# A change to a kernel

A Trainium2 kernel in raw Bass for eight cores. Each change is traced through the code before it is run; then its result is given, and at the end why.

## The inputs

The reference program's inputs, by name, type and shape, before any split over the cores:

~~~text
L0_attn_x: float32 [8, 4096, 1024]
L0_attn_bv_q: float32 [16, 64]
L0_attn_bv_k: float32 [16, 64]
L0_attn_bv_v: float32 [16, 64]
L0_ffn_w_gate: int32 [3072, 1024]
L0_ffn_w_up: int32 [3072, 1024]
L0_ffn_w_down: int32 [1024, 3072]
L1_attn_W_qkv: float32 [1024, 3072]
L1_attn_b_qkv: float32 [3072]
L1_attn_ln_w: float32 [1024]
L1_attn_ln_b: float32 [1024]
L1_ffn_packed_weight: int32 [262144]
L1_ffn_weight_scale: float32 [1]
L1_ffn_bias: float32 [1024]
~~~

## The kernel

This version passes the check below. Parts that the changes do not touch are left out, as marked.

~~~python
import numpy as np
import concourse.bass as bass
import concourse.mybir as mybir
import concourse.bass_utils as bass_utils
from contextlib import ExitStack
F32 = mybir.dt.float32
BF16 = mybir.dt.bfloat16
I32 = mybir.dt.int32
AF = mybir.ActivationFunctionType
ALU = mybir.AluOpType
AX = mybir.AxisListType
T = 4096
D = 1024
NB = 8
NH = 24
EPS = 1e-5
NF = 3
BANKS = 7
LOADS = 60
L_WD, L_QK, L_V, L_WT = 24, 48, 52, 56
TILES = 44
LAST = NB - 1
LEAD = 0.06
AHEAD = (0.06,)*8
CHUNKS = 8
ATS = 6
GROUP = 1
WRING = 5
JOBS = 8
SW = (128, 256, 384, 384, 256, 128)
SO = (0, 128, 384, 768, 1152, 1408)
BANDS = [(j, 128 * max(j - 2, 0), SW[j]) for j in range(6)]
HALVES = [(0, 0, 128), (1, 0, 256), (2, 0, 256), (3, 128, 128), (2, 256, 128), (3, 256, 256),
          (4, 256, 256), (5, 384, 128)]
def attention_visits(b):
# ... lines 36 to 44 left out
    def sums(group):
        items = [("av", b, first + 4 * j + k) for j in group for k in range(4)]
        if (group[-1] + 1) % (b + 1) == 0:
            items.append(("oe", b, group[-1] // (b + 1)))
        return items, 0.2 + 0.9 * len(group)
    for r in range(4 * n):
        c, p = divmod(2 * r, n)
        items, time = [], 0.0
        if r in due:
            items, time = sums(due[r])
        behind = 6 if b else 4
        if 2 * r > behind and (2 * r - behind) % n == 0:
            items.append(("ot", b, (2 * r - behind) // n - 1))
            time += 0.5
        if r == 0 and b < 2:
            items.append(("qs", b, 0))
        if p == n - 2 and (c < 7 or 0 < b < LAST):
            items.append(("qs", b, c + 1) if c < 7 else ("qs", b + 1, 0))
        g = first + 2 * r
        both = width(p) + width(p + 1)
        items += [("qk", b, g), ("qk", b, g + 1)]
        if r == 0 and b > 1:
            items.append(("ot", b - 1, 7))
        out.append((time + 0.1 + 0.23 * both, 0.4 + 0.8 * both, items))
    last = sums(due[4 * n + 1])[0] + ([("ot", b, 7)] if b in (0, LAST) else [])
    return out + [(0.0, 0.0, [("ot", b, 6)] + last if n == 4 else last)]
def attention_items(b):
    return [(scored / 2, item) if item[0] == "qk" else (0.0, item)
            for _, scored, items in attention_visits(b) for item in items]
def norm_items(stage, b):
    a, f, t = "a" + stage, "b" + stage, "t" + stage
    order = [(a, 0), (a, 1), (f, 0), (a, 2), (f, 1), (t, 0), (a, 3), (f, 2), (t, 1), (f, 3), (t, 2),
             (t, 3)]
    return [(1.2, (kind, b, i)) for kind, i in order]
def dense_items(b):
    out = []
    for h in range(NH):
        out += [(1.8, ("g", b, h)), (1.8, ("u", b, h))]
    if b == LAST:
        return out
    beside = dict(enumerate((("a2", 0), ("a2", 1), ("b2", 0), ("b2", 1), ("t2", 0), ("t2", 1)), 14))
    for n in range(24):
        out.append((1.8, ("y", b, n)))
        if n in beside:
            kind, i = beside[n]
            out.append((0.2, (kind, b, i)))
    for kind, i in (("a2", 2), ("a2", 3), ("b2", 2), ("b2", 3), ("t2", 2), ("t2", 3)):
        out.append((1.4, (kind, b, i)))
    out += [(1.8, ("q", b, o)) for o in range(8)]
    out.append((1.8, ("r", b, 0)))
    out += [(1.8, ("v", b, i)) for i in range(8)]
    js = range(6) if b else range(2, 6)
    out += [(0.9, ("s", b, j)) for j in js]
    return out
def last_items():
    b = LAST
    half = lambda g: ([("q", b, 8 * g + o) for o in range(8)] + [("r", b, g)])
    v = lambda i: [("v", b, i), ("v", b, 4 + i)]
    values = lambda g: [("v", b, 4 * h + 2 * g + k) for h in (0, 1) for k in (0, 1)]
    sums = lambda i: [("o", b, 2 * i), ("o", b, 2 * i + 1), ("ap", b, i)]
    chain = lambda i: [("bp", b, i), ("a3", b, i), ("b3", b, i), ("c3", b, i)]
    turn = lambda i: [("t3", b, i)]
    rows = lambda i: [("z", b, i), ("z", b, 4 + i), ("st", b, i)]
    y = lambda lo, hi: [("y", b, n) for n in range(lo, hi)]
    norm = lambda i: [("a2", b, i), ("a2", b, i + 1), ("b2", b, i), ("b2", b, i + 1)]
    t2 = lambda i: [("t2", b, i), ("t2", b, i + 1)]
    s = lambda *js: [("s", b, j) for j in js]
    return (y(0, 13) + norm(0) + y(13, 16) + t2(0) + half(0) + s(0, 1, 2) + v(0) + sums(0)
            + y(16, 20) + chain(0) + y(20, 24) + norm(2) + v(1) + s(3) + sums(1) + turn(0) + rows(0) + t2(2) + half(1) + chain(1)
            + s(4, 5, 6) + v(2) + sums(2) + turn(1) + s(7) + v(3) + sums(3) + [("bp", b, 2)] + rows(1) + [("a3", b, 2), ("bp", b, 3), ("b3", b, 2), ("c3", b, 2), ("a3", b, 3)]
            + turn(2) + [("b3", b, 3), ("c3", b, 3)] + rows(2) + turn(3) + rows(3))
def late_items(b):
    out = []
    for s in range(8):
        if s < 4:
            out += [(1.0, ("o", b, 2 * s)), (1.0, ("o", b, 2 * s + 1))]
        if 2 <= s < 6:
            out.append((1.5, ("b3", b, s - 2)))
        if 3 <= s < 7:
            out.append((1.0, ("t3", b, s - 3)))
        if 1 <= s < 5:
            out.append((1.5, ("bp", b, s - 1)))
        if 2 <= s < 6:
            out.append((1.0, ("c3", b, s - 2)))
        if 1 <= s < 5:
            out.append((1.5, ("a3", b, s - 1)))
        if s < 4:
            out.append((1.0, ("ap", b, s)))
        if 3 <= s < 7:
            out.append((1.0, ("z", b, s - 3)))
    for i in range(4):
        out += [(1.0, ("z", b, 4 + i)), (0.0, ("st", b, i))]
    return out
def prep_items(b):
    out = [("xl", b, i) for i in range(4)] if b != 1 else []
    for kind, i in (("pa", 0), ("pa", 1), ("pb", 0), ("pa", 2), ("pb", 1), ("pt", 0), ("pa", 3),
                    ("pb", 2), ("pt", 1), ("pb", 3), ("pt", 2), ("pt", 3)):
        out.append((kind, b, i))
    return out + [("ks", b, 0)]
def merged(*streams):
    return [item for _, item in merged_at(*streams)]
def merged_at(*streams):
    out = []
    for s, (lo, hi, items) in enumerate(streams):
        total, done = sum(cost for cost, _ in items) or 1.0, 0.0
        for n, (cost, item) in enumerate(items):
            out.append((lo + (hi - lo) * done / total, s, n, item))
            done += cost
    return [(at, item) for at, *_, item in sorted(out)]
def tensor_time(kind, b, i):
    if kind in ("a1", "b1", "t1") or kind in ("a2", "b2", "t2") and i > 1:
        return 1.0
    if kind == "s":
        return 9 * (BANDS if b < LAST else HALVES)[i][2] / 2300
    if kind in ("q", "r") and b == LAST:
        return 0.9
    if kind == "ot":
        return 0.5
    return {"pt": 0.5, "t1": 0.5, "t2": 0.5, "t3": 0.5, "pr": 1.8, "pc": 4.0, "g": 1.8, "u": 1.8,
            "y": 1.8, "q": 1.8, "r": 1.8, "v": 1.8, "o": 0.65, "z": 1.8}.get(kind, 0.0)
def placed(rest, visits):
    total = sum(tensor_time(*item) for item in rest)
    after = list(zip(visits, visits[1:]))
    gaps = lambda pace: [max(0.0, pace * one[1] - two[0]) for one, two in after]
    low, high = 0.0, 1000.0
    for _ in range(60):
        pace = (low + high) / 2
        low, high = (pace, high) if sum(gaps(pace)) < total else (low, pace)
    out, due, time = [], 0.0, 0.0
    rest = [(item, tensor_time(*item)) for item in rest]
    for (_, _, items), gap in zip(visits, gaps(pace) + [0.0]):
        while rest:
            item, cost = rest[0]
            whole = item[0] not in SPLIT or cost < tensor_time(*item)
            if time + cost * (0.5 if whole else 0.75) < due:
                time += cost
                out.append(rest.pop(0)[0])
            elif not whole and time + cost / 4 < due:
                time += cost / 2
                out.append(("h" + item[0], *item[1:]))
                rest[0] = (item, cost / 2)
            else:
                break
        out += items
        due += gap
    return out + [item for item, _ in rest]
def order():
    spread = lambda items: [(1.0, i) for i in items]
    product = [(1.8, ("pr", 0, n)) for n in range(16)] + [(4.0, ("pc", 0, 0))]
    seq = prep_items(0)[:4] + [("fa", 0, 0)] + prep_items(0)[4:]
    seq += [("w0", 0, 0), ("rc", 0, 0)] + [("wx", 0, n) for n in range(6)]
    seq += merged((0.0, 1.0, attention_items(0)), (0.9, 1.7, product), (1.001, 1.5, norm_items("1", 0)),
                  (1.3, 1.75, spread(prep_items(1))))
    streams = [(1.03, 1.35, spread([("wx", 0, n) for n in range(6, 12)])),
               (1.12, 1.28, spread([("tu", 0, i) for i in range(2)])),
               (1.46, 1.54, spread([("tu", 0, i) for i in range(2, 4)]))]
    for b in range(NB):
        if b > 1:
            start = b - AHEAD[b - 1]
            streams.append((start - 0.45, start - 0.12, spread(prep_items(b))))
        if b:
            streams.append((b + 1 - LEAD + 0.002, b + 1.002, norm_items("1", b)))
        streams.append((b + 1, b + 2 if b < LAST else b + 1.57, dense_items(b)))
        streams.append((b + 2, b + (2.36 if b < LAST - 1 else 2.5), late_items(b) if b < LAST else spread(last_items())))
    rest = merged_at(*streams)
    for b in range(1, NB):
        lo, hi = 1.12 if b == 1 else b - AHEAD[b - 1], b + 1 - AHEAD[b]
        part = [item for at, item in rest if lo <= at < hi]
        seq += [item for at, item in rest if at < lo] if b == 1 else []
        seq += placed(part, attention_visits(b))
    return seq + [item for at, item in rest if at >= hi]
USES_BANK = ("pt", "ot", "pr", "pc", "t1", "g", "u", "t2", "q", "r", "v", "s", "o", "t3", "z")
SPLIT = ("g", "u", "y", "q", "v", "z")
HALF = tuple("h" + kind for kind in SPLIT)
NORMS = ("pa", "a1", "a2", "ap", "a3")
def loads_of(kind, b, i):
    if kind in ("g", "u"):
        return [LOADS * b + i]
    if b == LAST and kind == "q" and i > 7:
        return [LOADS * NB + (i - 8) // 2]
    if b == LAST and kind in ("v", "z") and i % 4:
        first = LOADS * NB + (4 if i % 4 == 1 else 8) + 8 * (kind == "z") + 2 * (i // 4)
        return [first, first + 1]
    if kind == "q":
        return [LOADS * b + L_QK + i // 2]
    if kind == "y":
        return [LOADS * b + L_WD + i]
    if kind in ("v", "z"):
        first = {"v": L_V + 2 * (i // 4), "z": L_WT + 2 * (i // 4)}[kind]
        return [LOADS * b + first, LOADS * b + first + 1]
    return []
class Use:
    def __init__(self, bank, turn):
        self.bank, self.turn, self.number = bank, turn, None
class Load:
    def __init__(self, which):
        self.which, self.slot, self.before, self.turn, self.last = which, None, None, 0, None
        self.stored = 0
        n = which % LOADS
        if which >= LOADS * NB:
            n = n % 4 + (L_QK if n < 4 else L_V if n < 12 else L_WT)
        self.n = n
        self.tile = (n if n < L_WD else L_WD + (n - L_WD) % 12 if n < L_QK else
                     None if n < L_V else n - 16)
        b = which // LOADS
        last = 1 + n % 2 if n < L_WD else 0
        again = n >= L_WT or L_WD <= n < L_V
        self.converts = b <= last and not again
        self.stores = b == last and not again
class Plan:
    def __init__(self):
        base = order()
        self.step, self.unit_end = [], []
        for b in range(NB):
            for c in range(8):
                for p in range(4 * b + 4):
                    self.step.append((b, c, p))
                self.unit_end.append(len(self.step) - 1)
        nchunks = len(self.step) // 4
        self.use, self.job, self.load = {}, {}, {}
        place = {item: n for n, item in enumerate(base)}
        left, turns, held, n = [-1] * BANKS, [0] * BANKS, [], 0
        scored = max(place[item] for item in base if item[0] == "qk")
        self.slice = {}
        def take(item):
            banks = BANKS if item[1] == LAST and place[item[0:3]] > scored + 8 else NF
            bank = min((k for k in range(banks) if k not in held), key=lambda k: left[k])
            self.use[item] = Use(bank, turns[bank])
            left[bank], turns[bank] = place[item[0:3]], turns[bank] + 1
            return bank
        for item in base:
            kind, b, i = item
            if kind in HALF and kind != "hy":
                assert not held
                take((kind[1:], b, i))
            if kind in USES_BANK:
                if item not in self.use:
                    take(item)
                self.use[item].number = n
                n += 1
            if kind in ("y", "hy") and i % 6 == 0 and not held:
                held = [take(("y", b, i, 0))]
                held.append(take(("y", b, i, 1)))
            if kind == "hy" and i % 6 == 5:
                self.use["y", b, i - 5, 0].number, n = n, n + 1
            if kind == "y":
                if i % 6 == 5:
                    first, second = (self.use["y", b, i - 5, k] for k in (0, 1))
                    if first.number is None:
                        first.number, n = n, n + 1
                    second.number = n
                    for k in (0, 1):
                        left[held[k]] = place[item]
                    held = []
                self.slice[item] = n
                n += 1
            if item[0] in NORMS:
                self.job[item] = len(self.job)
            for one in loads_of(*item):
                self.load.setdefault(one, Load(one)).last = item
        free = [None] * WRING
        turns = {}
        for one in self.load.values():
            one.slot = min(range(WRING), key=lambda s: -1 if free[s] is None else place[free[s].last])
            one.before, free[one.slot] = free[one.slot], one
            turns[one.slot, one.converts] = one.turn = turns.get((one.slot, one.converts), 0) + 1
            if one.stores:
                turns[one.slot] = one.stored = turns.get(one.slot, 0) + 1
        for b in range(NB - 1):
            assert all(place["c3", b, k] < place["u", b + 1, 4 * u] for k, u in enumerate((2, 4, 5)))
            assert b > NB - 4 or place["ks", b + 2, 0] < place["o", b, 6] < place["c3", b, 3] < place["pt", b + 3, 0]
            assert place["o", b, 7] < place["u", b + 1, 13]
            assert place["v", b, 7] < place["t3", b, 0] < place["z", b, 7] < place["t2", b + 1, 0]
            assert place["u", b, NH - 1] < place["t1", b + 1, 0]
        jobs = list(self.job)
        for n in range(JOBS, len(jobs)):
            kind, b, i = jobs[n - JOBS]
            kind = {"pa": "pb", "ap": "bp"}.get(kind, "b" + kind[1])
            assert place[kind, b, i] < place[jobs[n]]
        self.converted = {one.tile: one for one in self.load.values() if one.stores}
        todo = list(self.load.values())
        self.seq = []
        chunk, summed, stored, at = CHUNKS, -1, -1, -1
        for item in base:
            if item[0] == "w0":
                while todo[0].before is None:
                    self.seq.append(("wl", 0, todo.pop(0).which))
# ... lines 332 to 340 left out
            while (chunk < nchunks and self.step[4 * chunk][0] <= stored
                   and (chunk < 2 * CHUNKS or summed >= 4 * (chunk - CHUNKS) + 3)):
                self.seq.append(("cl", 0, chunk))
                chunk += 1
            while todo and todo[0].before and at >= place[todo[0].before.last]:
                self.seq.append(("wl", 0, todo.pop(0).which))
    def t_use(self, k):
        return self.use["t" + "12"[k // 4 % 2], k // 8, k % 4].number
class Prog:
    def __init__(self, nc, es):
        self.nc, self.es, self.plan = nc, es, Plan()
        ein = lambda name, shape, dt: nc.dram_tensor(name, shape, dt, kind="ExternalInput").ap()
        mid = lambda name, shape, dt: nc.dram_tensor(name, shape, dt, kind="Internal").ap()
        self.XIN = ein("XIN", [T, D], F32)
        self.XOUT = nc.dram_tensor("XOUT", [T, D], F32, kind="ExternalOutput").ap()
# ... lines 356 to 360 left out
        self.pk = ein("pk", [128, 2048], I32)
        cols = dict(bvq=8, bvk=8, bvv=8, bq=8, bk=8, wsc=1, bv=D, lnw=D, lnb=D, bias=D)
        self.ncols = 6
        self.cin = {n: ein(n, [128, w], F32) for n, w in cols.items()}
# ... lines 365 to 367 left out
        sb = lambda name, shape, dt: es.enter_context(nc.sbuf_tensor(name, shape, dt))
# ... lines 369 to 373 left out
        self.half = sb("half", [128, 1], F32)
        self.b2 = [sb(f"b2{n}", [128, 8, 2], BF16) for n in "qk"]
        self.cq = sb("cq", [128, 8], F32)
        self.wtk = sb("wtk", [128, 8], BF16)
# ... lines 378 to 399 left out
        self.kl = sb("kl", [128, 8, 6 * 128], BF16)
# ... lines 401 to 405 left out
        kl = self.kl.ap().rearrange("p c k -> p (c k)")
# ... lines 407 to 410 left out
        klf = self.kl.ap().rearrange("p c k -> p (c k)")
        self.wk_at = [self.h[:, n * 2048:(n + 1) * 2048] for n in range(4)]
        self.wq_at = [vl[:, n * 2048:(n + 1) * 2048] for n in range(3)] + [klf[:, 4096:6144]]
        self.st6 = [sb(f"st6{i}", [128, 12], F32) for i in range(JOBS)]
        self.mv = [sb(f"mv{i}", [128, 2], F32) for i in range(JOBS)]
# ... lines 416 to 422 left out
        ps = lambda name, shape, dt: es.enter_context(nc.psum_tensor(name, shape, dt))
        self.S = [ps(f"S{i}", [128, 2, 512], F32) for i in range(2)]
        self.O = ps("O", [128, 512], F32)
        self.F = [ps(f"F{i}", [128, 512], F32) for i in range(NF)]
        self.Fb = [f.bitcast(BF16)[:] for f in self.F]
        for S in self.S:
# ... lines 429 to 431 left out
        sem = lambda n: es.enter_context(nc.semaphore(n))
        self.ld, self.io, self.msk, self.sgn, self.scl = map(sem, "ld io msk sgn scl".split())
        self.ldr = sem("ldr")
        self.al, self.b2d, self.pcd, self.pce = map(sem, "al b2d pcd pce".split())
        self.ast = sem("ast")
        self.tun, self.tst = sem("tun"), [sem(f"tst{i}") for i in range(2)]
# ... lines 438 to 445 left out
        self.kvs, self.ost = sem("kvs"), sem("ost")
        self.pf = sem("pf")
        self.fr = [sem(f"fr{i}") for i in range(BANKS)]
        self.qs, self.qk, self.sa, self.mk, self.av, self.oe = map(sem, "qs qk sa mk av oe".split())
# ... lines 450 to 453 left out
    def values(self, b):
        return self.vkl if b == 1 else self.vst[:]
    def keys_stored(self, e, b):
        e.wait_ge(*((self.kss, 16 * (b + 1)) if b < 2 else (self.kvs, 16 * (b - 1))))
    def values_stored(self, e, b):
        e.wait_ge(*((self.vst0, 16 * (b + 1)) if b < 2 else (self.kvt, 16 * (b - 1))))
    def keys(self, b):
        return self.hk if b == 1 else self.kst[:] if b else self.fq[:]
    def banded(self, b, i):
        return [(j, SO[j] + 128 * (i - max(j - 2, 0))) for j in (i, i + 1, i + 2) if b or j > 1]
    def masked(self, b, s0, n):
        if b == LAST:
            return self.fq[:].rearrange("p c k -> p (c k)")[:, s0:s0 + n]
        return self.h[:, 6656 + s0:6656 + s0 + n]
    def centred(self, n):
        if n // 4 == LAST:
            row = self.x[(LAST + 1) % 3]
            return row[:, n % 4, :], row.bitcast(I32)[:, n % 4, :]
        if n % 4 == 3:
            kst = self.kst[:].rearrange("p c k -> p (c k)")
            return kst.bitcast(F32)[:, 0:1024], kst.bitcast(I32)[:, 0:1024]
        z0 = (2048, 4096, 5120)[n % 4]
        return self.hf[:, z0:z0 + 1024], self.hi[:, z0:z0 + 1024]
def wait(e, sem, value):
    if value > 0:
        e.wait_ge(sem, value)
def wait_free(e, G, u):
    wait(e, G.fr[u.bank], u.turn)
def wait_freed(e, G, item):
    u = G.plan.use[item]
    e.wait_ge(G.fr[u.bank], u.turn + 1)
def wait_filled(e, G, item):
    number = G.plan.slice[item] if item[0] == "y" else G.plan.use[item].number
    e.wait_ge(G.pf, number + 1)
def wait_weights(e, G, load):
    one = G.plan.load[load]
    e.wait_ge((G.wc if one.converts else G.wl)[one.slot], 16 * one.turn)
def wait_slot(e, G, one):
    if one.before is not None:
        wait_filled(e, G, one.before.last)
        if one.before.stores:
            e.wait_ge(G.wst[one.slot], 16 * one.before.stored)
def sync_program(G, e):
    P = G.plan
    back, names = set(), list(G.cin)
    for kind, b, i in P.seq:
# ... lines 500 to 513 left out
        elif kind == "ks" and b > 1:
            for n in range(4):
                wait_freed(e, G, ("pt", b, n))
            e.dma_start(out=G.kvd[:, b, :, 0:512].rearrange("c p k -> p c k"),
                        in_=G.keys(b)).then_inc(G.kvs, 16)
# ... lines 519 to 526 left out
        elif kind == "tu":
            e.wait_ge(G.tun, 8 * (i + 1))
            e.dma_start(out=G.wb[TILES - 4 + i], in_=G.unpacked[i % 2]).then_inc(G.tst[i % 2], 16)
        elif kind == "pr" and i == 15:
            for n in range(16):
                wait_freed(e, G, ("pr", 0, n))
            for m in range(4):
                e.dma_start(out=G.ad[m], in_=G.aout[:, 2 * m:2 * m + 2].rearrange("p t n j -> p (t n j)")
# ... lines 535 to 565 left out
def gpsimd_program(G, e):
    P = G.plan
    def rstd(item):
        J = P.job[item]
        e.wait_ge(G.la, J + 1)
        e.tensor_tensor(out=G.rs[J % JOBS][:], in0=G.ve[J % JOBS][:], in1=G.half[:],
                        op=ALU.pow).then_inc(G.lp, 1)
    def convert(one):
        wait_slot(e, G, one)
        n = one.tile
        src = G.wgu[n] if n < 24 else G.wv[n - 36]
        e.dma_start(out=G.w[one.slot][:], in_=src).then_inc(G.wc[one.slot], 16)
# ... lines 578 to 581 left out
    for item in P.seq:
        kind, b, i = item
        if kind in NORMS:
            rstd(item)
        elif kind == "b2":
            if b == 0 and i == 0:
                e.wait_ge(G.ldr, 80)
# ... lines 589 to 597 left out
        elif kind == "fa":
            for n in range(4):
                e.wait_ge(G.xl[n], 16)
            for n in range(4):
                e.dma_start(out=G.wk_at[n], in_=G.wkt[n]).then_inc(G.al, 16)
                e.dma_start(out=G.wq_at[n], in_=G.wqt[n]).then_inc(G.al, 16)
            for n in range(4):
                e.dma_start(out=G.x[1][:, n, :], in_=G.XIN[(4 + n) * 128:(5 + n) * 128, :]
                            ).then_inc(G.x1l[n], 16)
        elif kind == "ks" and b < 2:
# ... lines 608 to 610 left out
            for n in range(4):
                wait_freed(e, G, ("pt", b, n))
            e.dma_start(out=G.kvd[:, b, :, 0:512].rearrange("c p k -> p c k"),
                        in_=G.keys(b)).then_inc(G.kss, 16)
# ... lines 615 to 620 left out
def scalar_program(G, a):
    P = G.plan
    def attend(b, g):
        _, c, p = P.step[g]
        n = 512 - 128 * p if p < 4 else 512
        a.wait_ge(G.qk, g + 1)
        wait(a, G.av, g - ATS + 1)
        a.activation(out=G.at[g % ATS][:, :, 0:n], in_=G.S[g % 2][:, :, 0:n], func=AF.Sigmoid,
                     scale=0.5).then_inc(G.sa, 1)
# ... lines 630 to 633 left out
    for item in P.seq:
        kind, b, i = item
# ... lines 636 to 638 left out
        if kind == "b3" and b == LAST:
            J = P.job["a3", b, i]
# ... lines 641 to 643 left out
            continue
        if kind not in ("pr", "g", "q", "r", "o") and (kind != "t3" or b < LAST):
            continue
        u = P.use[item]
        F, freed = G.F[u.bank], G.fr[u.bank]
        a.wait_ge(G.pf, u.number + 1)
        if kind == "pr":
            n, t0 = i // 2, i % 2 * 4
            a.activation(out=G.aout[:, t0:t0 + 4, n, :], in_=F[:].rearrange("p (t j) -> p t j", t=4),
                         func=AF.Copy).then_inc(freed, 1)
        elif kind == "g":
            if i > 1 or b:
                wait_freed(a, G, ("u", b if i > 1 else b - 1, (i - 2) % NH))
            a.activation(out=G.sg[i % 2][:], in_=F[:], func=AF.Sigmoid,
                         scale=1.0 / 127.0).then_inc(G.sd, 1)
        elif kind == "q":
# ... lines 660 to 666 left out
            a.activation(out=G.h[:, o * 512 + lo:o * 512 + lo + n], in_=F[:, 0:n], func=AF.Identity,
                         bias=G.cq[:, o:o + 1], scale=1.0 / 512.0).then_inc(freed, 1)
        elif kind == "t3":
            a.activation(out=G.fm[:, :, i * 128:(i + 1) * 128],
                         in_=G.Fb[u.bank][:, 0:1024].rearrange("p (c k) -> p c k", c=8), func=AF.Copy
# ... lines 672 to 686 left out
def tensor_program(G, t):
    P = G.plan
    def scores(b, g):
# ... lines 690 to 697 left out
        for h in (0, 1):
            r = slice(64 * h, 64 * h + 64)
            mm = t.matmul(G.S[g % 2][:, h, 0:512 - q0], keys[r, p % 4 * 128:p % 4 * 128 + 128],
                          Q[r, q0:512], start=True, stop=True)
        mm.then_inc(G.qk, 1)
    def sums(b, g):
        _, c, p = P.step[g]
# ... lines 705 to 713 left out
        for h in (0, 1):
            mm = t.matmul(G.O[64 * h:64 * h + 64, q0:512], values[:, 64 * h:64 * h + 64],
                          G.at[g % ATS][:, h, 0:512 - q0], start=p == 0, stop=p == 4 * b + 3,
                          tile_position=(0, 64 * h))
        mm.then_inc(G.av, 1)
    def turn_bf16(part, u):
        for c in range(8):
            mm = t.transpose(G.Fb[u.bank][:, c * 128:(c + 1) * 128], part(c), G.idb[:])
        mm.then_inc(G.pf, 1)
    def turn_f32(src, u):
        for i in range(4):
            mm = t.transpose(G.F[u.bank][:, i * 128:(i + 1) * 128], src[:, i * 128:(i + 1) * 128],
                             G.idf[:])
        mm.then_inc(G.pf, 1)
    def weights(load):
        return G.w[P.load[load].slot]
    def features(load, w0, u, part):
        for dc in part:
            mm = t.matmul(G.F[u.bank][:], weights(load)[:, w0 + dc * 128:w0 + dc * 128 + 128],
                          G.fq[:, dc, :], start=dc == 0, stop=dc == 7)
        if dc == 7:
            mm.then_inc(G.pf, 1)
    def token_rows(tile, loads, u, part):
        for dc in part:
            if dc % 4 == 0:
                wait_weights(t, G, loads[dc // 4])
            mm = t.matmul(G.F[u.bank][:], tile(dc),
                          weights(loads[dc // 4])[:, dc % 4 * 512:dc % 4 * 512 + 512],
                          start=dc == 0, stop=dc == 7)
        if dc == 7:
            mm.then_inc(G.pf, 1)
    def down(b, n, part):
        load = LOADS * b + L_WD + n
        wait_weights(t, G, load)
        for k in [p // 4 for p in part[::4]]:
            u, i = P.use["y", b, n - n % 6, k], 2 * (n // 12) + k
            if n % 6 == 0:
                wait_free(t, G, u)
            for j in range(4):
                h0 = (n % 6 * 4 + j) * 512 + i * 128
                mm = t.matmul(G.F[u.bank][:], G.h[:, h0:h0 + 128],
                              weights(load)[:, j * 512:j * 512 + 512],
                              start=n % 6 == 0 and j == 0, stop=n % 6 == 5 and j == 3)
            if k or n % 6 == 5:
                mm.then_inc(G.pf, 1)
    def turned(b, dc):
        k0 = 4 * b % 6 * 128
        if k0 <= 256:
            return ((G.kl[:, dc, k0:k0 + 512], 0, 512),)
        return ((G.kl[:, dc, 512:768], 0, 256), (G.kl[:, dc, 0:256], 256, 512))
    def product(n, u):
        it, jh = divmod(n, 2)
        for oc in range(8):
            wq, wk = G.wq_at[it // 2], G.wk_at[oc // 2]
            w0, k0 = (it % 2 * 8 + oc) * 128, oc % 2 * 1024 + jh * 512
            mm = t.matmul(G.F[u.bank][:], wq[:, w0:w0 + 128], wk[:, k0:k0 + 512], start=oc == 0,
                          stop=oc == 7)
        mm.then_inc(G.pf, 1)
    def bias_products(u):
        bq, bk = G.b2
        F = G.F[u.bank]
        for n in range(8):
            for oc in range(8):
                k0 = oc % 2 * 1024 + n * 128
                t.matmul(F[:, 2 * n:2 * n + 2], G.wk_at[oc // 2][:, k0:k0 + 128], bq[:, oc, :],
                         start=oc == 0, stop=oc == 7)
            for oc in range(8):
                w0 = (n % 2 * 8 + oc) * 128
                t.matmul(F[:, 16 + 2 * n:18 + 2 * n], G.wq_at[n // 2][:, w0:w0 + 128], bk[:, oc, :],
                         start=oc == 0, stop=oc == 7)
        for n in range(16):
            mm = t.matmul(F[0:1, 32:34], bq[:, n // 2, n % 2:n % 2 + 1], bk[:, n // 2, :],
                          start=n == 0, stop=n == 15)
        mm.then_inc(G.pf, 1)
    def scored(b, load, half, w0, u, part):
        for dc in part:
            for keys, lo, hi in turned(b, dc) if half is None else ((turned(b, dc)[half][0], 0, 256),):
                mm = t.matmul(G.F[u.bank][:, lo:hi], weights(load)[:, w0 + dc * 128:w0 + dc * 128 + 128],
                              keys, start=dc == 0 and lo == 0, stop=dc == 7 and hi == (512 if half is None
                                                                                       else 256))
        if dc == 7:
            mm.then_inc(G.pf, 1)
    def row(b, half, u):
        for dc in range(8):
            for keys, lo, hi in turned(b, dc) if half is None else ((turned(b, dc)[half][0], 0, 256),):
                mm = t.matmul(G.F[u.bank][0:1, lo:hi], G.wtk[:, dc:dc + 1], keys, start=dc == 0 and lo == 0,
                              stop=dc == 7 and hi == (512 if half is None else 256))
        mm.then_inc(G.pf, 1)
    def band_scores(b, i, u):
        j, q0, width = (BANDS if b < LAST else HALVES)[i]
        k0 = (4 * b - 2 + j) % 6 * 128
        for dc in range(8):
            mm = t.matmul(G.F[u.bank][:, 0:width], G.kl[:, dc, k0:k0 + 128],
                          G.h[:, dc * 512 + q0:dc * 512 + q0 + width], start=dc == 0, stop=False)
        mm = t.matmul(G.F[u.bank][:, 0:width], G.ones[:], G.srow[:, q0:q0 + width], start=False,
                      stop=True)
        mm.then_inc(G.pf, 1)
    def band_sums(b, i, half, u):
        tiles = G.banded(b, i)
        for n, (j, s0) in enumerate(tiles):
            mm = t.matmul(G.F[u.bank][:], G.masked(b, s0, 128),
                          G.vl[:, (4 * b - 2 + j) % 6, half * 512:half * 512 + 512], start=n == 0,
                          stop=n == len(tiles) - 1)
        mm.then_inc(G.pf, 1)
    t.wait_ge(G.msk, 9)
    begun = None
    for item in P.seq:
        kind, b, i = item
        part = range(8)
        if kind in HALF:
            kind, part, begun = kind[1:], range(4), (kind[1:], b, i)
        elif item == begun:
            part, begun = range(4, 8), None
        if kind == "qk":
            scores(b, i)
        elif kind == "av":
            sums(b, i)
        elif kind == "y":
            if i < 6 and part[0] == 0:
                wait_freed(t, G, ("u", b, 4 * i + 3))
            down(b, i, part)
        if kind not in USES_BANK:
            continue
        u, loads = P.use[kind, b, i], loads_of(kind, b, i)
        if kind == "pt":
            t.wait_ge(G.vb, 4 * b + i + 1)
            wait_free(t, G, u)
            turn_bf16(lambda c: G.values(b)[:, c, i, :], u)
        elif kind in ("t1", "t2"):
            k = 8 * b + 4 * (kind == "t2") + i
            t.wait_ge(G.xb, k + 1)
            wait_free(t, G, u)
            turn_bf16(lambda c: G.xnt[k % 2][:, c * 128:(c + 1) * 128], u)
        elif kind == "t3":
            t.wait_ge(G.qb, 4 * b + i + 1)
            wait_free(t, G, u)
            turn_bf16(lambda c: G.xq[i % 2][:, c * 128:(c + 1) * 128], u)
        elif kind == "ot":
            t.wait_ge(G.oe, 8 * b + i + 1)
            wait_free(t, G, u)
            turn_f32(G.of[i % 2], u)
        elif kind in ("g", "u"):
            if part[0] == 0:
                if kind == "g" and i == 0:
                    for n in range(4):
                        wait_freed(t, G, ("t1", b, n))
                wait_weights(t, G, loads[0])
                wait_free(t, G, u)
            features(loads[0], 1024 * (kind == "u"), u, part)
        elif kind == "pr":
            if i == 0:
                t.wait_ge(G.al, 128)
            wait_free(t, G, u)
            product(i, u)
        elif kind == "pc":
            t.wait_ge(G.b2d, 4)
            wait_free(t, G, u)
            bias_products(u)
        elif kind == "r":
            wait_free(t, G, u)
            row(b, i if b == LAST else None, u)
        elif kind == "q":
            if part[0] == 0:
                if i % 8 == 0:
                    for n in range(4) if b < LAST else (i // 4, i // 4 + 1):
                        wait_freed(t, G, ("t2", b, n))
                wait_weights(t, G, loads[0])
                wait_free(t, G, u)
            scored(b, loads[0], i // 8 if b == LAST else None, 1024 * (i % 2), u, part)
        elif kind == "v":
            if part[0] == 0:
                wait_free(t, G, u)
            k0 = (4 * b + i % 4) % 6 * 128
            token_rows(lambda dc: G.kl[:, dc, k0:k0 + 128], loads, u, part)
        elif kind == "s":
            half = i // 4 if b == LAST else 0
            wait_freed(t, G, ("q", b, 8 * half + 7))
            wait_freed(t, G, ("r", b, half))
            wait_free(t, G, u)
            band_scores(b, i, u)
        elif kind == "o":
            if b < LAST:
                wait_freed(t, G, ("v", b, 7))
                wait_freed(t, G, ("s", b, i // 2 + 2))
            else:
                wait_freed(t, G, ("v", b, 4 + i // 2))
                wait_freed(t, G, ("s", b, (2, 3, 6, 7)[i // 2]))
            wait_free(t, G, u)
            band_sums(b, i // 2, i % 2, u)
        elif kind == "z":
            if part[0] == 0:
                wait_freed(t, G, ("t3", b, i % 4))
                wait_free(t, G, u)
            k0 = i % 4 * 128
            token_rows(lambda dc: G.fm[:, dc, k0:k0 + 128], loads, u, part)
def vector_program(G, v):
    P = G.plan
    con = G.con
    def statistics(item, row):
        J = P.job[item]
        st, mv = G.st6[J % JOBS], G.mv[J % JOBS]
        v.bn_stats(out=st[:, 0:6], in_=row[:, 0:512])
        v.bn_stats(out=st[:, 6:12], in_=row[:, 512:1024]).then_inc(G.ls, 1)
        v.wait_ge(G.ls, J + 1)
        v.bn_aggr(out=mv[:], in_=st[:]).then_inc(G.lv, 1)
        v.wait_ge(G.lv, J + 1)
        v.tensor_scalar(out=G.ve[J % JOBS][:], in0=mv[:, 1:2], scalar1=EPS, scalar2=None,
                        op0=ALU.add).then_inc(G.la, 1)
    def normalise(item, out, row, done):
        J = P.job[item]
        v.wait_ge(G.lp, J + 1)
        v.tensor_scalar(out=out, in0=row, scalar1=G.mv[J % JOBS][:, 0:1], scalar2=G.rs[J % JOBS][:],
                        op0=ALU.subtract, op1=ALU.mult).then_inc(done, 1)
    def scale(b, i):
        n, J = 4 * b + i, P.job["a3", b, i]
        mean, rs = G.mv[J % JOBS][:, 0:1], G.rs[J % JOBS][:]
# ... lines 930 to 950 left out
    def clip(b, i):
# ... lines 952 to 959 left out
        if n > 1:
            wait_filled(v, G, ("t3", (n - 2) // 4, (n - 2) % 4))
        v.tensor_scalar(out=G.xq[n % 2][:], in0=zi, scalar1=127.0, scalar2=None,
                        op0=ALU.min).then_inc(G.qb, 1)
    def wait_filled_tile(k):
        if k > 1:
            v.wait_ge(G.pf, P.t_use(k - 2) + 1)
    def unpack(n):
        half, g = divmod(n, 2)
# ... lines 969 to 996 left out
    for item in P.seq:
        kind, b, i = item
# ... lines 999 to 1011 left out
        elif kind == "qs":
            if b == 0 and i == 0:
# ... lines 1014 to 1016 left out
                for n in (0, 1):
                    two, one = G.b2[n], con["b" + "qk"[n]]
                    v.tensor_copy(out=two[:, :, 0], in_=one[:]).then_inc(G.b2d, 1)
                    v.wait_ge(G.b2d, 2 * n + 1)
                    v.tensor_tensor(out=two[:, :, 1], in0=one[:], in1=two[:, :, 0],
                                    op=ALU.subtract).then_inc(G.b2d, 1)
                v.wait_ge(G.scl, 1)
            g = 4 * (8 * sum(range(1, b + 1)) + i * (b + 1))
            if b:
                v.wait_ge(G.cl[g // 4 % CHUNKS], 16 * (g // 4 // CHUNKS))
            elif i == 0:
                for n in range(4):
                    wait_freed(v, G, ("pt", 0, n))
            if 8 * b + i > 1:
                v.wait_ge(G.qk, P.unit_end[8 * b + i - 2] + 1)
# ... lines 1032 to 1039 left out
        elif kind == "oe":
# ... lines 1041 to 1044 left out
            v.tensor_scalar(out=G.of[i % 2][:], in0=G.O[:], scalar1=con["bvv"][:, i:i + 1],
                            scalar2=None, op0=ALU.mult).then_inc(G.oe, 1)
        elif kind == "a1":
            wait_freed(v, G, ("ot", b, 7))
            statistics(item, x[:, i, :])
        elif kind == "a2":
            wait_freed(v, G, ("y", b, 12 * (i // 2) + 6, i % 2))
            statistics(item, x[:, i, :])
        elif kind in ("b1", "b2"):
            k = 8 * b + 4 * (kind == "b2") + i
            wait_filled_tile(k)
            normalise(("a" + kind[1], b, i), G.xnt[k % 2][:], x[:, i, :], G.xb)
# ... lines 1057 to 1077 left out
        elif kind == "y" and i % 6 == 5:
            for k in (0, 1):
                u = P.use["y", b, i - 5, k]
                part = x[:, 2 * (i // 12) + k, i // 6 % 2 * 512:i // 6 % 2 * 512 + 512]
                v.wait_ge(G.pf, u.number + 1)
                v.scalar_tensor_tensor(out=part, in0=G.F[u.bank][:], scalar=1.0 / 127.0, in1=part,
                                       op0=ALU.mult, op1=ALU.add).then_inc(G.fr[u.bank], 1)
        if kind not in USES_BANK or kind in ("pr", "q", "r", "o") or kind == "t3" and b == LAST:
            continue
        u = P.use[item]
        F, Fb, freed = G.F[u.bank], G.Fb[u.bank], G.fr[u.bank]
        v.wait_ge(G.pf, u.number + 1)
        if kind == "pt":
            if b > 2:
                G.keys_stored(v, b - 1)
            v.tensor_copy(out=G.keys(b)[:, :, i * 128:(i + 1) * 128],
                          in_=Fb[:, 0:1024].rearrange("p (c k) -> p c k", c=8)).then_inc(freed, 1)
        elif kind in ("t1", "t2", "t3"):
            fm, k0 = G.fq if kind == "t1" else G.fm, i * 128
            if kind == "t2":
                fm, k0 = G.kl, (4 * b + i) % 6 * 128
                if b == 0 and i == 0:
                    v.wait_ge(G.tst[0], 32)
                    v.wait_ge(G.tst[1], 32)
            if kind == "t1" and b == i == 0:
                G.keys_stored(v, 0)
            v.tensor_copy(out=fm[:, :, k0:k0 + 128],
                          in_=Fb[:, 0:1024].rearrange("p (c k) -> p c k", c=8)).then_inc(freed, 1)
        elif kind == "pc":
            one = lambda n: F[:, n:n + 16].rearrange("p (c k) -> p c k", k=2)
            v.tensor_copy(out=G.cq[:], in_=one(0)[:, :, 0]).then_inc(G.pcd, 1)
# ... lines 1109 to 1153 left out
_NC = []
def _get_nc():
    if not _NC:
        nc = bass.Bass("TRN2", target_bir_lowering=False, dynamic_dma_scratch_size=8192)
        with ExitStack() as es:
            G = Prog(nc, es)
# ... lines 1160 to 1167 left out
def _stage_consts(inputs):
# ... lines 1169 to 1190 left out
    b = g("L1_attn_b_qkv")
    c["bq"], c["bk"], c["bv"] = cols(b[:1024]), cols(b[1024:2048]), rows(b[2048:])
    c["lnw"], c["lnb"] = rows(g("L1_attn_ln_w")), rows(g("L1_attn_ln_b"))
    c["bias"] = rows(g("L1_ffn_bias"))
# ... lines 1195 to 1197 left out
def kernel(**inputs):
    x = np.asarray(inputs["L0_attn_x"]).astype(np.float32)
    consts = _stage_consts(inputs)
    nc = _get_nc()
    in_maps = [dict(consts, XIN=np.ascontiguousarray(x[b])) for b in range(8)]
    res = bass_utils.run_bass_kernel_spmd(nc, in_maps, core_ids=list(range(8)))
    return np.stack([np.asarray(res.results[b]["XOUT"]) for b in range(8)], axis=0).astype(np.float32)
~~~

## The check

Each version is built for the chip and then run in the instruction-level simulator with its race detector on. The run must end, and the outputs must be finite and agree with the reference within bounds. A version can fail by a data race, a semaphore race, a deadlock, NaN or inf, wrong values, a read of memory that it has not written, or a refusal by the build. The simulator fills memory that was never written with NaN and refuses most reads of bytes that still belong to an earlier tile. The race detector takes semaphore waits and drains, with what follows from them, as order. Queue order serves between TensorE's matmuls and transposes, except in the row-tile case below; on another engine it does not order a compute instruction's write after an earlier compute instruction's read, whatever the distance. It also counts as data races, when nothing orders them, two engines on one PSUM bank and 32-partition quadrant, reads included; two matmuls from different row tiles of one tiling mode into one bank and quadrant; and two Pool instructions in which different Q7 cores both read or both write the same 16 partitions, the cores being counted from each operand's start partition. A wait on an engine's compute instruction covers its earlier compute instructions. Most reads of SBUF or PSUM bytes last written under another tensor's name are refused, padding included.

## Change 1, to the kernel above

~~~diff
--- before.py
+++ after.py
@@ -88,11 +88,12 @@
         if n in beside:
             kind, i = beside[n]
             out.append((0.2, (kind, b, i)))
-    for kind, i in (("a2", 2), ("a2", 3), ("b2", 2), ("b2", 3), ("t2", 2), ("t2", 3)):
-        out.append((1.4, (kind, b, i)))
+    out += [(0.7, (kind, b, i)) for kind, i in (("a2", 2), ("a2", 3), ("b2", 2), ("b2", 3))]
+    out += [(1.8, ("v", b, i)) for i in range(2)]
+    out += [(0.7, ("t2", b, i)) for i in (2, 3)]
+    out += [(1.8, ("v", b, i)) for i in range(2, 7)]
     out += [(1.8, ("q", b, o)) for o in range(8)]
-    out.append((1.8, ("r", b, 0)))
-    out += [(1.8, ("v", b, i)) for i in range(8)]
+    out += [(1.8, ("r", b, 0)), (1.8, ("v", b, 7))]
     js = range(6) if b else range(2, 6)
     out += [(0.9, ("s", b, j)) for j in js]
     return out
@@ -152,15 +153,17 @@
             done += cost
     return [(at, item) for at, *_, item in sorted(out)]
 def tensor_time(kind, b, i):
-    if kind in ("a1", "b1", "t1") or kind in ("a2", "b2", "t2") and i > 1:
+    if kind in ("a1", "b1", "t1"):
         return 1.0
+    if kind in ("a2", "b2", "t2") and i > 1:
+        return 0.2
     if kind == "s":
         return 9 * (BANDS if b < LAST else HALVES)[i][2] / 2300
     if kind in ("q", "r") and b == LAST:
         return 0.9
     if kind == "ot":
         return 0.5
-    return {"pt": 0.5, "t1": 0.5, "t2": 0.5, "t3": 0.5, "pr": 1.8, "pc": 4.0, "g": 1.8, "u": 1.8,
+    return {"pt": 0.5, "t1": 0.5, "t2": 0.5, "t3": 0.5, "pr": 1.8, "px": 0.5, "pc": 0.5, "g": 1.8, "u": 1.8,
             "y": 1.8, "q": 1.8, "r": 1.8, "v": 1.8, "o": 0.65, "z": 1.8}.get(kind, 0.0)
 def placed(rest, visits):
     total = sum(tensor_time(*item) for item in rest)
@@ -190,7 +193,9 @@
     return out + [item for item, _ in rest]
 def order():
     spread = lambda items: [(1.0, i) for i in items]
-    product = [(1.8, ("pr", 0, n)) for n in range(16)] + [(4.0, ("pc", 0, 0))]
+    product = [(1.8, ("pr", 0, n)) for n in range(8)]
+    for n in range(8):
+        product += [(1.8, ("pr", 0, 8 + n)), (0.5, ("px", 0, n) if n < 7 else ("pc", 0, 0))]
     seq = prep_items(0)[:4] + [("fa", 0, 0)] + prep_items(0)[4:]
     seq += [("w0", 0, 0), ("rc", 0, 0)] + [("wx", 0, n) for n in range(6)]
     seq += merged((0.0, 1.0, attention_items(0)), (0.9, 1.7, product), (1.001, 1.5, norm_items("1", 0)),
@@ -282,6 +287,10 @@
                     take(item)
                 self.use[item].number = n
                 n += 1
+            if kind == "px" and i == 0:
+                held = [take(("pc", 0, 0))]
+            if kind == "pc":
+                held = []
             if kind in ("y", "hy") and i % 6 == 0 and not held:
                 held = [take(("y", b, i, 0))]
                 held.append(take(("y", b, i, 1)))
@@ -769,22 +778,22 @@
             mm = t.matmul(G.F[u.bank][:], wq[:, w0:w0 + 128], wk[:, k0:k0 + 512], start=oc == 0,
                           stop=oc == 7)
         mm.then_inc(G.pf, 1)
-    def bias_products(u):
+    def bias_products(n, u):
         bq, bk = G.b2
         F = G.F[u.bank]
-        for n in range(8):
-            for oc in range(8):
-                k0 = oc % 2 * 1024 + n * 128
-                t.matmul(F[:, 2 * n:2 * n + 2], G.wk_at[oc // 2][:, k0:k0 + 128], bq[:, oc, :],
-                         start=oc == 0, stop=oc == 7)
-            for oc in range(8):
-                w0 = (n % 2 * 8 + oc) * 128
-                t.matmul(F[:, 16 + 2 * n:18 + 2 * n], G.wq_at[n // 2][:, w0:w0 + 128], bk[:, oc, :],
-                         start=oc == 0, stop=oc == 7)
-        for n in range(16):
-            mm = t.matmul(F[0:1, 32:34], bq[:, n // 2, n % 2:n % 2 + 1], bk[:, n // 2, :],
-                          start=n == 0, stop=n == 15)
-        mm.then_inc(G.pf, 1)
+        for oc in range(8):
+            k0 = oc % 2 * 1024 + n * 128
+            t.matmul(F[:, 2 * n:2 * n + 2], G.wk_at[oc // 2][:, k0:k0 + 128], bq[:, oc, :],
+                     start=oc == 0, stop=oc == 7)
+        for oc in range(8):
+            w0 = (n % 2 * 8 + oc) * 128
+            t.matmul(F[:, 16 + 2 * n:18 + 2 * n], G.wq_at[n // 2][:, w0:w0 + 128], bk[:, oc, :],
+                     start=oc == 0, stop=oc == 7)
+        if n == 7:
+            for k in range(16):
+                mm = t.matmul(F[0:1, 32:34], bq[:, k // 2, k % 2:k % 2 + 1], bk[:, k // 2, :],
+                              start=k == 0, stop=k == 15)
+            mm.then_inc(G.pf, 1)
     def scored(b, load, half, w0, u, part):
         for dc in part:
             for keys, lo, hi in turned(b, dc) if half is None else ((turned(b, dc)[half][0], 0, 256),):
@@ -832,6 +841,11 @@
             if i < 6 and part[0] == 0:
                 wait_freed(t, G, ("u", b, 4 * i + 3))
             down(b, i, part)
+        elif kind == "px":
+            if i == 0:
+                t.wait_ge(G.b2d, 4)
+                wait_free(t, G, P.use["pc", 0, 0])
+            bias_products(i, P.use["pc", 0, 0])
         if kind not in USES_BANK:
             continue
         u, loads = P.use[kind, b, i], loads_of(kind, b, i)
@@ -866,9 +880,7 @@
             wait_free(t, G, u)
             product(i, u)
         elif kind == "pc":
-            t.wait_ge(G.b2d, 4)
-            wait_free(t, G, u)
-            bias_products(u)
+            bias_products(7, u)
         elif kind == "r":
             wait_free(t, G, u)
             row(b, i if b == LAST else None, u)
@@ -882,6 +894,7 @@
             scored(b, loads[0], i // 8 if b == LAST else None, 1024 * (i % 2), u, part)
         elif kind == "v":
             if part[0] == 0:
+                wait_freed(t, G, ("t2", b, i % 4))
                 wait_free(t, G, u)
             k0 = (4 * b + i % 4) % 6 * 128
             token_rows(lambda dc: G.kl[:, dc, k0:k0 + 128], loads, u, part)
~~~

### Trace

1. The diff, in order.
 - `dense_items`: a2/b2/t2 2 and 3 cost 0.7. v0, v1 go before t2 2, 3; v2..v6 follow, then q0..q7, r, v7. Touches the load order, F banks, `kl`, `vl`.
 - `tensor_time`: new costs for `placed`; `px` and `pc` 0.5.
 - `order`: pr0..pr7, then pr8, px0, ..., pr14, px6, pr15, pc.
 - `Plan`: bank of pc taken at px0 and put in `held` until pc.
 - `bias_products(n, u)`: one n per call; the scalar group and the `pf` increment only at n == 7.
 - Tensor program: `px` branch with the `b2d` wait and bank wait; `pc` calls n = 7.
 - `v` branch: adds `wait_freed(t, G, ("t2", b, i % 4))`.

2. Is the pc bank reserved and counted correctly? At px0, `px` is not in `USES_BANK`, so no number is given; `held = [take(("pc", 0, 0))]` creates the Use and sets `left[bank]` to the place of pc. pr9..pr15, t1 and pt then choose among the other two of NF = 3 banks, because `take` excludes `held`. At pc the item is already in `self.use`, so it is not taken again; its number is the current n, and `held = []` follows. One number matches the single `mm.then_inc(G.pf, 1)` at n == 7; px0..px6 increment nothing. The `pf` count agrees.

3. Can `held` meet the y code or the assertion on halves? All pr, px and pc items are merged into `seq` before `rest` is appended, and halves come only from `placed`. The merge holds only attention 0, product, norm 1 of block 0, and preparation of block 1, with no y. Neither the assertion nor the y holding can see the pc bank.

4. Can the reserved bank deadlock? At px0 TensorE waits for `fr[bank] >= turn`. The prior use has its evacuation at an earlier place in the sequence. A later user of the same bank can be taken only after pc, with turn + 1, and VectorE frees pc at its item. With two banks for the rest, each wait still points backwards in the sequence, so no cycle forms.

5. Do px calls have their operands? `al >= 128` is awaited at pr0, long before px0, and covers all eight weight loads (8 x 16). `b2d >= 4` is awaited at px0; the four increments are in VectorE's item `qs 0 0`, at the start of attention 0. For n = 0 the columns are F[:, 0:2] and F[:, 16:18]; n = 3 gives 6:8 and 22:24; n = 7 gives 14:16 and 30:32, then F[0:1, 32:34]. This is the old set. `wq_at[n // 2]` runs over 0..3. All reads fall no later in the sequence than pc, which is still after pr15, so a writer that waited for pc stays behind them.

6. Does spreading the groups lose sums? `start=True` clears written-bits over the whole bank and its quadrants, but not data, as the Trainium skill states under PSUM. Each eight-matmul group closes within one call before the next opens, and no other item writes the held bank. Completed columns keep their data.

7. v before q: does it read written `kl`? v0 reads slot 4b % 6, written by VectorE at t2 0; v1 that of t2 1. In the blocks before the last, the q branch formerly waited for all four t2 before any v. Now v0 waits `fr` of t2 0, v1 of t2 1; v2, v3 come after t2 2, 3 in the list; v4..v7 use i % 4 = 0..3. q0 still waits for all four, covering r and s. In the last block t2(0) precedes v(0), v(1), and t2(2) precedes v(2), v(3), so the new wait never points forward.

8. Does evacuating v earlier overwrite `vl` under the previous block? o of b-1 reads six slots. `late_items(b-1)` starts at b+1 and its o items fall in the first half of a 0.36 span. New v0 sits after 86.4 + 43.2 + 1.2 + 2.8 = 133.6 of 169.2, at b + 1.79. VectorE waits for v's `pf` number, larger than o's, and the Trainium skill says matmuls complete in program order. The reads are over.

9. Does o see all values? `wait_freed(t, G, ("v", b, 7))`: v7 remains the last v, and v is evacuated by VectorE (ScalarE skips it), whose earlier instructions that wait covers. The s waits are unchanged.

10. Ring of five. With y19..y23 in five slots, V0..V3 take those of y19..y22 and QK0 that of y23. The v3 uses end first, so QK1 and QK2 take the slots of V0 and V1. For QK3 the slots hold QK0 (last q1), QK1 (last q3), QK2 (last q5) and V2, V3 (last v7); it takes QK0's. V2 and V3 stay through q0..q7. The in-order `todo` needs only v3 and q1 passed, both before the needed q. Semaphore turns are computed from the same walk.

11. Stores in block 0: V0 converts and stores, and QK1 follows in its slot. `wait_slot` waits `wst[slot]`. QK formerly followed down-projection loads that also convert and store, but that alone does not close it: the lines issuing the stores are left out. Nothing printed shows a store tied to an item after QK1.

12. Norm buffers: b2 2 and b2 3 wait for t2 0 and t2 1 filled, both beside y. t2 2, 3 now sit near b + 1.81, before b1 of the next block, which comes after b + 1.94, so `xb` order holds. Job reuse: a2 2, a2 3, b2 2, b2 3 remain close, within eight jobs.

13. The assertions: u23 moves from 84.6/173.4 to 84.6/169.2, i.e. to b + 1.5, still before t1 of b+1, which comes after b + 1.94. u13 and the earlier u items move later against c3 and o7, the direction asked. v7 precedes s and hence t3, which starts after b + 2.

14. pr15 moves to about 0.9 + 0.8 x 28.7/32.8 = 1.60, from 0.9 + 0.8 x 27/32.8 = 1.56. Its sync store of `ad` is still before all block 0 q loads, which come with `rest`. The waits on `ast` are left out.

15. Weighing: no printed line leads to a failure. The riskiest new access is v0's read of `kl` before q's combined wait, closed by `wait_freed(t, G, ("t2", b, i % 4))`; next is the pc bank, closed by `held` and `wait_free`. What remains is in unseen waits for stores and aliased `vl`, `kl` regions. The forecast is a pass.

Verdict before the run: it passes the check (chance of passing: 83 in 100).

### Result

The version passed the check. It also gave the right result on a Trainium2 chip.

## Why change 1 passed

A near version failed with a data race:

~~~text
RaceCondition: Single-core race (core 0)
READ(kl) without proper synchronization with prior op WRITE(kl) which is DVE instruction #335, but this READ is only synchronized with DVE instructions through #334.
Prior Instruction I-27183 : DVE TensorCopy out=[dt.bfloat16@kl_set+256:[[6144, 128], [768, 8], [1, 128]]] in=[dt.bfloat16@F0_set:[[1024, 128], [1, 1024]]]  update:S[fr0]++1
Current Instruction I-9698 :  PE Matmult out=[dt.float32@F2_set:[[512, 128], [1, 512]]] in=[dt.bfloat16@w3_set:[[2048, 128], [1, 512]], dt.bfloat16@kl_set+256:[[6144, 128], [1, 128]]] start_tensor_calc=True stop_tensor_calc=False tile_size=(128, 128) tile_position=(0, 0) 
~~~

From that version to this one (the hunks that bear on the fault; 6 others are left out):

~~~diff
--- before.py
+++ after.py
@@ -886,4 +895,5 @@
         elif kind == "v":
             if part[0] == 0:
+                wait_freed(t, G, ("t2", b, i % 4))
                 wait_free(t, G, u)
             k0 = (4 * b + i % 4) % 6 * 128
~~~

The easiest place to break is the new order in `dense_items`: v0 to v6 now precede q0. In the blocks before the last, the `q` branch waits, at `i % 8 == 0`, for all four `("t2", b, n)` evacuations. In the old order that wait also stood in front of every `v`, whose `token_rows` reads `G.kl[:, dc, k0:k0 + 128]`. TensorE now reaches v0 without it.

The near version has the moved items but lacks `wait_freed(t, G, ("t2", b, i % 4))`. Its message shows it: a DVE TensorCopy writes `kl` at +256 (slot 1 if the offset is in bytes, slot 2 if it is in elements; the message gives no unit), incrementing `fr0`. A PE Matmult into F2 with `start_tensor_calc=True` reads `kl` there, ordered only through DVE #334 while the write is #335. The access patterns are those of a `t2` copy and of a `v` item's `token_rows`; which `t2` and which `v` they are is not settled, and the message names no block.

The added line waits for the bank increment attached to that very copy. v4 to v7 name the same four copies by `i % 4`, and each copy stands earlier in the sequence, also in `last_items`. The deciding rule is the check's: semaphore waits give order across engines.

The other hunks keep counts whole: `held` reserves the pc bank, and only n == 7 increments `pf`. `take` also sets `left` of that bank to the place of pc, later than that of any item before pc, so `min` would pass the bank over even without `held` (not run).

The trace in hindsight. Step 7 decided it, naming the lost cover of the q wait and the line that replaces it.

Step 8 is false in "133.6 of 169.2" and "b + 1.79": its case needs b of at least 1, where six `s` items make the total 171.0 and v0 falls at about b + 1.78. Step 13 gives "84.6/173.4 to 84.6/169.2" as general; that is block 0 only, and later blocks before the last have 175.2 and 171.0. Step 14 is false in "28.7/32.8" and "1.60": 14.4 + 7 x 2.3 is 30.5, so pr15 falls at about 1.64. Step 11 is false in "down-projection loads that also convert and store": `again` is true for `L_WD <= n < L_V`, so those loads do neither, and a QK load behind a V load that stores is new in block 0. In step 13 the u items of the last block do not move, since `dense_items` returns early there. No conclusion changes.

Steps 11 and 14 left stores and `ast` waits open, and step 15 the aliased regions; the pass reports no fault there.

To carry over. When items are reordered on one engine, list the waits that the formerly earlier item performed, and check that for each item now ahead of it the writer of every tile it reads is waited for, by the item itself or by an earlier wait on that engine.
